# A change to a kernel

A Trainium2 kernel in Tile for eight cores. Each change is traced through the code before it is run; then its result is given, and at the end why.

## The inputs

From the reference program:

~~~python
kernel_name = 'mk_seq_preln_d1_jaxref_r4_24bb2b'
~~~

The reference program's inputs, by name, type and shape, before any split over the cores:

~~~text
L0_attn_x: bfloat16 [2, 2048, 256]
L0_attn_Wq: bfloat16 [256, 256]
L0_attn_Wk: bfloat16 [64, 256]
L0_attn_Wv: bfloat16 [64, 256]
L0_attn_Wg: bfloat16 [64, 256]
L0_attn_Wo: bfloat16 [256, 256]
L0_attn_q_gain: bfloat16 [16]
L0_attn_lambda_param: bfloat16 [16]
L0_ffn_gate_w: bfloat16 [16, 256]
L0_ffn_gate_b: bfloat16 [16]
L0_ffn_We1: bfloat16 [16, 256, 128]
L0_ffn_be1: bfloat16 [16, 128]
L0_ffn_We2: bfloat16 [16, 128, 256]
L0_ffn_be2: bfloat16 [16, 256]
L0_ffn_We3: bfloat16 [16, 256, 128]
L0_ffn_be3: bfloat16 [16, 128]
L0_ffn_ws1: bfloat16 [256, 256]
L0_ffn_bs1: bfloat16 [256]
L0_ffn_ws2: bfloat16 [256, 256]
L0_ffn_bs2: bfloat16 [256]
L0_ffn_ws3: bfloat16 [256, 256]
L0_ffn_bs3: bfloat16 [256]
~~~

## The kernel

This version passes the check below. Parts that the changes do not touch are left out, as marked.

~~~python
import math
import ml_dtypes
import numpy as np
import concourse.bass as bass
from concourse import mybir
from concourse.kernels.custom_comms.mesh import (
    tile_mesh_allgather_device,
    tile_mesh_alltoall_device,
)
F = mybir.dt.float32
B = mybir.dt.bfloat16
AF = mybir.ActivationFunctionType
ALU = mybir.AluOpType
AX = mybir.AxisListType
RG = [list(range(8))]
S = 2048
D = 256
NT = S // 128
# ... lines 19 to 25 left out
        "L0_attn_Wk": (heads, None),
        "L0_attn_Wv": (heads, None),
        "L0_attn_Wg": (heads, None),
        "L0_attn_q_gain": (heads,),
        "L0_attn_lambda_param": (heads,),
    }
def _tables():
    bf = ml_dtypes.bfloat16
    angles = (np.arange(0, 16, 2, dtype=np.float32) / np.float32(16)) * np.float32(math.pi)
    pos = np.arange(S, dtype=np.float32)
    radius = np.float32(1.0) / (np.float32(1.0) + pos[:, None] * np.float32(0.01))
    ang = (pos[:, None] * angles[None, :].astype(np.float32)).astype(np.float32)
    cos = radius * np.cos(ang.astype(np.float64)).astype(np.float32)
    sin = radius * np.sin(ang.astype(np.float64)).astype(np.float32)
    cc = np.concatenate([cos, cos], 1).reshape(NT, 128, 16).transpose(1, 0, 2)
    ss = np.concatenate([sin, -sin], 1).reshape(NT, 128, 16).transpose(1, 0, 2)
    rot = np.stack([cc, ss], 2).astype(np.float32)
    k = np.arange(128)
    ident = np.eye(128, dtype=np.float32)
    cmask = np.where(k[:, None] <= k[None, :], np.float32(3e38), np.float32(0))
    cst = np.concatenate([ident, cmask], 1).astype(bf)
    iblk = np.zeros((64, 4, 256), np.float32)
# ... lines 48 to 59 stand in the diff
    T = {k: nc.inline_tensor(v, name="tbl_" + k) for k, v in _tables().items()}
    x = ins["L0_attn_x"]
    I32 = mybir.dt.int32
    SC = 1.0 / math.sqrt(8.0)
    ISSUE = object()
    def rsqrt(pool, xin, shape, nm):
        y = pool.tile(shape, F, name=nm + "y")
        a = pool.tile(shape, F, name=nm + "a")
        nc.vector.tensor_scalar(a[:].bitcast(I32), xin[:].bitcast(I32), 1, None, op0=ALU.logical_shift_right)
        nc.vector.tensor_scalar(y[:].bitcast(I32), a[:].bitcast(I32), -1.0, float(0x5F3759DF), op0=ALU.mult, op1=ALU.add)
        for _ in range(2):
            nc.vector.tensor_tensor(a[:], y[:], y[:], op=ALU.mult)
            nc.vector.scalar_tensor_tensor(a[:], a[:], -0.5, xin[:], op0=ALU.mult, op1=ALU.mult)
            nc.vector.scalar_tensor_tensor(y[:], a[:], 1.5, y[:], op0=ALU.add, op1=ALU.mult)
        return y
    with (
        tc.sbuf_pool(name="const", bufs=1) as cp,
        tc.sbuf_pool(name="work", bufs=2) as wp,
        tc.sbuf_pool(name="ppool", bufs=12) as pp,
        tc.psum_pool(name="ps_s", bufs=3) as ps_s,
        tc.psum_pool(name="ps_m", bufs=1) as ps_m,
        tc.tile_pool(name="dram", bufs=1, space=bass.MemoryType.DRAM) as dp,
# ... lines 82 to 97 stand in the diff
            turn["i"] += 1
            i = turn["i"] % 2
# ... lines 100 to 113 stand in the diff
        xt = []
        for g in range(4):
            xt.append(cp.tile([128, 4, D], B, name=f"x{g}"))
        nc.sync.dma_start(out=xt[0][:, 0:2, :], in_=x[0, 0:256, :].rearrange("(t p) d -> p t d", p=128))
        nc.sync.dma_start(out=wall[64:80, :], in_=ins["L0_attn_Wk"][:, :])
        nc.sync.dma_start(out=wall[80:96, :], in_=ins["L0_attn_Wv"][:, :])
        nc.scalar.dma_start(out=wall[96:112, :], in_=ins["L0_attn_Wg"][:, :])
        nc.scalar.dma_start(out=cst[:], in_=T["cst"][:, :])
        ident = cst[:, 0:128]
        cmask = cst[:, 128:256]
        rot = cp.tile([128, NT, 2, 16], F, name="rot")
        nc.gpsimd.dma_start(out=rot[:], in_=T["rot"][:, :, :, :])
        nc.sync.dma_start(out=xt[0][:, 2:4, :], in_=x[0, 256:512, :].rearrange("(t p) d -> p t d", p=128))
        gl = cp.tile([128, 24], B, name="gl")
        nc.scalar.dma_start(out=gl[:, 0:4], in_=ins["L0_attn_q_gain"][:].partition_broadcast(128))
        nc.scalar.dma_start(out=gl[:, 4:8], in_=ins["L0_attn_lambda_param"][:].partition_broadcast(128))
        km = cp.tile([128, 2], F, name="km")
        nc.scalar.dma_start(out=km[:], in_=T["km"][:, :])
        warm = cp.tile([1, 2], F, name="warm")
        nc.vector.memset(warm[:], 0.0)
        nc.scalar.activation(warm[:, 1:2], warm[:, 0:1], AF.Exp)
# ... lines 135 to 138 left out
        ystage = []
        for g in range(4):
            t = cp.tile([128, 4, 128], B, name=f"yst{g}")
            nc.sync.dma_start(
                out=t[:, :, 64:128],
                in_=x[0, 512 * g : 512 * g + 512, bass.ds(rof, 64)].rearrange("(t p) d -> p t d", p=128),
            )
            ystage.append(t)
        we1 = cp.tile([128, 18, 2, 128], B, name="we1")
        we3 = cp.tile([128, 18, 2, 128], B, name="we3")
        we2 = cp.tile([128, 18, D], B, name="we2")
        lr1 = cp.tile([128, 18, 128], B, name="lr1")
        lr3 = cp.tile([128, 18, 128], B, name="lr3")
        won = cp.tile([128, 2, D], B, name="won")
        nc.sync.dma_start(out=won[:], in_=ins["L0_attn_Wo"][:, :].rearrange("(c n) k -> n c k", c=2))
        woi = cp.tile([128, 4, D], B, name="woi")
        nc.sync.dma_start(out=woi[64:128, :, :], in_=T["iblk"][:, :, :])
        gwn = cp.tile([16, D], B, name="gwn")
        nc.sync.dma_start(out=gwn[:], in_=ins["L0_ffn_gate_w"][:, :])
        for wt, lr, a, s in ((we1, lr1, "L0_ffn_We1", "L0_ffn_ws1"), (we3, lr3, "L0_ffn_We3", "L0_ffn_ws3")):
            for c in range(2):
                nc.sync.dma_start(out=wt[:, 0:16, c, :], in_=ins[a][:, 128 * c : 128 * c + 128, :].rearrange("e d i -> d e i"))
                nc.sync.dma_start(out=wt[:, 16:18, c, :], in_=ins[s][128 * c : 128 * c + 128, :].rearrange("d (e i) -> d e i", e=2))
            nc.sync.dma_start(out=lr[:, 0:16, :], in_=ins[a][:, 255, :].partition_broadcast(128))
# ... lines 163 to 168 stand in the diff
        nc.sync.dma_start(out=gl[:, 8:24], in_=ins["L0_ffn_gate_b"][:].partition_broadcast(128))
        wsum = cp.tile([112, 1], F, name="wsum")
        nc.vector.tensor_reduce(wsum[:], wall[:], axis=AX.X, op=ALU.add)
        wmean = cp.tile([112, 1], F, name="wmean")
        nc.vector.tensor_scalar(wmean[:], wsum[:], 1.0 / D, None, op0=ALU.mult)
        wc = cp.tile([112, D], B, name="wc")
        nc.vector.tensor_scalar(wc[:], wall[:], wmean[:, 0:1], None, op0=ALU.subtract)
# ... lines 176 to 182 stand in the diff
        nc.vector.tensor_copy(gain5[:, 0:4], gl[:, 0:4])
        lam8 = cp.tile([128, 8], F, name="lam8")
        nc.vector.memset(lam8[:], 1.0)
        nc.vector.tensor_copy(lam8[:, 4:8], gl[:, 4:8])
        QT, KA, KB, V = [], [], [], []
        qtoks, ktoks = [], []
        for g in range(4):
            qtok = cp.tile([128, 4, 128], B, name=f"qtok{g}")
            ktok = cp.tile([128, 4, 128], B, name=f"ktok{g}")
            vt = cp.tile([128, 4, 2, 9], B, name=f"v{g}")
            nc.gpsimd.memset(qtok[:], 0.0)
            nc.gpsimd.memset(ktok[:], 0.0)
            nc.gpsimd.memset(ktok[:].rearrange("p t (h r) -> p t h r", h=4)[:, :, :, 16:18], 1.0)
            nc.gpsimd.memset(vt[:, :, :, 8:9], 1.0)
            qtoks.append(qtok)
            ktoks.append(ktok)
            V.append(vt)
            QT.append(cp.tile([128, 512], B, name=f"QT{g}"))
            KA.append(cp.tile([128, 512], B, name=f"KA{g}"))
            KB.append(cp.tile([128, 512], B, name=f"KB{g}"))
        def prologue(g, t0, nt, first):
            xg = xt[g]
            nm = f"{g}_{t0}"
            xT = wp.tile([128, 2, 4, 128], B, name="xT")
            qk = wp.tile([128, 4, 112], F, name="qk")
# ... lines 208 to 236 stand in the diff
            rt = rot[:, 4 * g + t0 : 4 * g + t0 + nt, :, :]
            cs = rt[:, :, 0, :].unsqueeze(2).broadcast_to([128, nt, 5, 16])
            sn = rt[:, :, 1, :].unsqueeze(2)
            nc.gpsimd.tensor_tensor(qa[:, 0:nt], qv, cs, op=ALU.mult)
            nc.gpsimd.tensor_tensor(qb[:, 0:nt, :, 0:8], qv[:, :, :, 8:16], sn[:, :, :, 0:8].broadcast_to([128, nt, 5, 8]), op=ALU.mult)
            nc.gpsimd.tensor_tensor(qb[:, 0:nt, :, 8:16], qv[:, :, :, 0:8], sn[:, :, :, 8:16].broadcast_to([128, nt, 5, 8]), op=ALU.mult)
            nc.gpsimd.tensor_tensor(qa[:, 0:nt], qa[:, 0:nt], qb[:, 0:nt], op=ALU.add)
            vr = wp.tile([128, nt, 6], F, name=f"vr{nt}")
            ss = wp.tile([128, nt, 5], F, name=f"ss{nt}")
            nc.vector.tensor_scalar(vr[:, :, 5:6], mv[:, 0:nt, 1:2], 1e-5, None, op0=ALU.add)
            nc.vector.tensor_reduce(ss[:], sq[:, 0:nt, :].rearrange("p t (h r) -> p t h r", h=5), axis=AX.X, op=ALU.add)
            nc.vector.scalar_tensor_tensor(vr[:, :, 0:5], vr[:, :, 5:6].broadcast_to([128, nt, 5]), 16 * EPS_F, ss[:], op0=ALU.mult, op1=ALU.add)
# ... lines 249 to 285 stand in the diff
            ss = [ps_s.tile([128, 2, 512], F, name=f"s_{ci}_{j}_{hp}", tag="s") for hp in range(2)]
            for c in range(2):
                K = (KA if c == 0 else KB)[j // 4]
                for h in (2, 3, 0, 1):
                    nc.tensor.matmul(
                        ss[h // 2][:, h % 2, c * w : c * w + w],
                        K[32 * h : 32 * h + 32, kk],
                        QT[g][32 * h : 32 * h + 32, qs],
                        start=True,
# ... lines 295 to 316 stand in the diff
                        qb = (qlo - q0) // 128 + i
                        o = c * w + 128 * i
                        nc.tensor.matmul(
                            pvv[:, qb, c * 4 + h, :],
                            ps[h // 2][:, h % 2, o : o + 128],
                            V[j // 4][:, j % 4, c, :],
                            start=False,
                            stop=True,
                            skip_group_check=True,
                        )
        rcvs = {}
        def finish_chunk(ci, pvv):
            g, t0 = ci // 2, 2 * (ci % 2)
            rec = wp.tile([128, 2, 8, 1], F, name="rec")
            nc.vector.reciprocal(rec[:], pvv[:, :, :, 8:9])
            nc.vector.tensor_tensor(rec[:, :, :, 0], rec[:, :, :, 0], lam8[:].unsqueeze(1).broadcast_to([128, 2, 8]), op=ALU.mult)
            a = wp.tile([128, 2, 8, 8], F, name="a")
            nc.vector.tensor_tensor(a[:], pvv[:, :, :, 0:8], rec[:].broadcast_to([128, 2, 8, 8]), op=ALU.mult)
# ... lines 335 to 343 stand in the diff
                hf = ci % 2
                nc.vector.tensor_copy(snds[g][:, 4 * hf : 4 * hf + 4, :].rearrange("p s t -> p (s t)"), py[:, 0:256])
                if hf == 0:
                    return
                f, sd, hb = g, snds[g], 64
            else:
                sd = cp.tile([128, 8, 32], B, name=f"snd{ci}")
                nc.vector.tensor_copy(sd[:].rearrange("p s t -> p (s t)"), py[:, 0:256])
                f, hb = ci - 3, 32
            rcv = cp.tile([128, 8, hb], B, name=f"rcv{ci}")
            tile_mesh_alltoall_device(tc, rcv[:], sd[:], replica_groups=RG, stream="yx")
# ... lines 355 to 392 stand in the diff
            hb = C // 8
# ... lines 394 to 409 stand in the diff
            nc.vector.bn_stats(st[:], x2[:])
            mv = wp.tile([n, 2], F, name=f"mv2{n}")
            nc.vector.bn_aggr(mv[:], st[:])
            ve = wp.tile([n, 1], F, name=f"ve2{n}")
            nc.vector.tensor_scalar(ve[:], mv[:, 1:2], 1e-5, None, op0=ALU.add)
# ... lines 415 to 531 stand in the diff
                nc.sync.dma_start(
# ... lines 533 to 561 stand in the diff
            if ci not in pvs:
                pv = pvbank[:, 256 * (ci % 2) : 256 * (ci % 2) + 256]
                nc.vector.memset(pv[:, 0:144], 0.0)
# ... lines 565 to 590 stand in the diff
~~~

## The check

Each version is built for the chip and then run in the instruction-level simulator with its race detector on. The run must end, and the outputs must be finite and agree with the reference within bounds. A version can fail by a data race, a semaphore race, a deadlock, NaN or inf, wrong values, a read of memory that it has not written, or a refusal by the build. The simulator fills memory that was never written with NaN and refuses most reads of bytes that still belong to an earlier tile. Tile gives a tile its slot at its first write; tiles of one tag take their slots in the order in which the code first writes them, while other ready work may be reordered; a deadlock over slots is found when the kernel is built.

## Change 1, to the kernel above

~~~diff
--- before.py
+++ after.py
@@ -48,12 +48,15 @@
     for r in range(4):
         for i in range(64):
             iblk[i, r, 64 * r + i] = 1
+    sel = np.zeros((16, 16, 128), np.float32)
+    for e in range(16):
+        sel[e, e, :] = 1
     km = np.zeros((128, 2), np.float32)
     for p in range(128):
         q = p % 32
         km[p, 0] = 1.0 if (q < 8 or q == 16) else 0.0
         km[p, 1] = 1.0 if (8 <= q < 16 or q == 17) else 0.0
-    return dict(rot=np.ascontiguousarray(rot), cst=cst, iblk=iblk.astype(bf), km=km)
+    return dict(sel=sel.astype(bf), rot=np.ascontiguousarray(rot), cst=cst, iblk=iblk.astype(bf), km=km)
 def kernel(tc, ins, outs):
     nc = tc.nc
     out = outs[0]
@@ -82,16 +85,7 @@
     ):
         pvbank = ps_m.tile([128, 512], F, name="pvbank")
         mbank = ps_m.tile([128, 512], F, name="mbank")
-        turn = {"i": 0, "last": None}
-        def chain(inst):
-            if turn["last"] is not None:
-                tc.add_manual_dep(
-                    inst.ins,
-                    turn["last"].name,
-                    mybir.DependencyInfo(mybir.DependencyClass.NoSync, mybir.DependencyReason.DATA),
-                    reason="accumulation groups of one bank stay apart",
-                )
-            turn["last"] = inst.ins
+        turn = {"i": 0}
         def slot(name, s=False):
             if s:
                 return ps_s.tile([128, 1024], F, name=name, tag="s")[:, 0:256]
@@ -100,14 +94,6 @@
             return mbank[:, 256 * i : 256 * i + 256]
         def slotb(name, s=False):
             return slot(name, s).bitcast(B)
-        def mm(in_s, *args, **kw):
-            i = nc.tensor.matmul(*args, **kw)
-            if not in_s:
-                chain(i)
-        def tr(in_s, *args):
-            i = nc.tensor.transpose(*args)
-            if not in_s:
-                chain(i)
         wall = cp.tile([112, D], B, name="wall")
         nc.scalar.dma_start(out=wall[0:64, :], in_=ins["L0_attn_Wq"][:, :])
         cst = cp.tile([128, 256], B, name="cst")
@@ -163,6 +149,8 @@
             nc.sync.dma_start(out=lr[:, 16:18, :], in_=ins[s][255, :].rearrange("(e i) -> e i", e=2).partition_broadcast(128))
         nc.sync.dma_start(out=we2[:, 0:16, :], in_=ins["L0_ffn_We2"][:, :, :].rearrange("e i d -> i e d"))
         nc.sync.dma_start(out=we2[:, 16:18, :], in_=ins["L0_ffn_ws2"][:, :].rearrange("(e i) d -> i e d", e=2))
+        sel = cp.tile([16, 16, 128], B, name="sel")
+        nc.sync.dma_start(out=sel[:], in_=T["sel"][:, :, :])
         be2 = cp.tile([17, D], B, name="be2")
         nc.sync.dma_start(out=be2[0:16, :], in_=ins["L0_ffn_be2"][:, :])
         nc.sync.dma_start(out=be2[16:17, :], in_=ins["L0_ffn_bs2"][:].rearrange("(o d) -> o d", o=1))
@@ -176,7 +164,7 @@
         wT = cp.tile([128, 2, 112], B, name="wT")
         pw = slotb("pw", True)
         for c in range(2):
-            tr(True, pw[:, 128 * c : 128 * c + 112], wc[:, 128 * c : 128 * c + 128], ident[0:112, 0:112])
+            nc.tensor.transpose(pw[:, 128 * c : 128 * c + 112], wc[:, 128 * c : 128 * c + 128], ident[0:112, 0:112])
         nc.vector.tensor_copy(wT[:], pw[:, 0:256].rearrange("p (c o) -> p c o", c=2)[:, :, 0:112])
         gain5 = cp.tile([128, 5], F, name="gain5")
         nc.vector.memset(gain5[:], 1.0)
@@ -208,29 +196,40 @@
             sq = wp.tile([128, 4, 80], F, name="sq")
             st = wp.tile([128, 4, 6], F, name="st")
             mv = wp.tile([128, 4, 2], F, name="mv")
-            for u in range(0, nt, 2):
+            us = range(0, nt, 2)
+            yield len(us), 0
+            pxs = []
+            for u in us:
                 px = slotb(f"px{nm}_{u}", first)
                 for i in range(2):
                     for c in range(2):
                         o = (c * 2 + i) * 128
-                        tr(first, px[:, o : o + 128], xg[:, t0 + u + i, 128 * c : 128 * c + 128], ident)
+                        nc.tensor.transpose(px[:, o : o + 128], xg[:, t0 + u + i, 128 * c : 128 * c + 128], ident)
+                pxs.append(px)
+            yield None
+            for u, px in zip(us, pxs):
                 nc.vector.tensor_copy(xT[:, :, u : u + 2, :], px.rearrange("p (c t n) -> p c t n", c=2, t=2))
-                yield
+            for t in range(nt):
+                nc.vector.bn_stats(st[:, t, :], xg[:, t0 + t, :])
+                nc.vector.bn_aggr(mv[:, t, :], st[:, t, :])
+            yield len(us), 0
+            pqs = []
+            for u in us:
                 pq = slot(f"pq{nm}_{u}", first)
                 pqv = pq[:, 0:224].rearrange("p (t o) -> p t o", t=2)
                 for i in range(2):
                     for c in range(2):
-                        mm(first, pqv[:, i, :], xT[:, c, u + i, :], wT[:, c, :], start=(c == 0), stop=(c == 1))
+                        nc.tensor.matmul(pqv[:, i, :], xT[:, c, u + i, :], wT[:, c, :], start=(c == 0), stop=(c == 1))
+                pqs.append(pqv)
+            yield None
+            for u, pqv in zip(us, pqs):
                 if first:
                     nc.scalar.copy(qk[:, u : u + 2, :], pqv)
                     nc.scalar.activation(sq[:, u : u + 2, :], pqv[:, :, 0:80], AF.Square)
                 else:
                     nc.vector.tensor_copy(qk[:, u : u + 2, :], pqv)
-                    nc.gpsimd.tensor_tensor(sq[:, u : u + 2, :], qk[:, u : u + 2, 0:80], qk[:, u : u + 2, 0:80], op=ALU.mult)
-                for i in range(2):
-                    nc.vector.bn_stats(st[:, u + i, :], xg[:, t0 + u + i, :])
-                    nc.vector.bn_aggr(mv[:, u + i, :], st[:, u + i, :])
-                yield
+            if not first:
+                nc.gpsimd.tensor_tensor(sq[:, 0:nt, :], qk[:, 0:nt, 0:80], qk[:, 0:nt, 0:80], op=ALU.mult)
             qa = wp.tile([128, 4, 5, 16], F, name="qa")
             qb = wp.tile([128, 4, 5, 16], F, name="qb")
             qv = qk[:, 0:nt, 0:80].rearrange("p t (h r) -> p t h r", h=5)
@@ -249,37 +248,41 @@
             rr = rsqrt(wp, vr, [128, nt, 6], f"rr{nt}")
             rg = wp.tile([128, nt, 5], F, name=f"rg{nt}")
             nc.vector.scalar_tensor_tensor(rg[:], rr[:, :, 0:5], 4.0, gain5[:].unsqueeze(1).broadcast_to([128, nt, 5]), op0=ALU.mult, op1=ALU.mult)
-            yield
             qd = qtoks[g][:, t0 : t0 + nt, :].rearrange("p t (h r) -> p t h r", h=4)[:, :, :, 0:16]
             kd = ktoks[g][:, t0 : t0 + nt, :].rearrange("p t (h r) -> p t h r", h=4)[:, :, :, 0:16]
             nc.vector.tensor_tensor(qd, qa[:, 0:nt, 0:4, :], rg[:, :, 0:4].unsqueeze(3).broadcast_to([128, nt, 4, 16]), op=ALU.mult)
             nc.vector.tensor_tensor(
                 kd, qa[:, 0:nt, 4:5, :].broadcast_to([128, nt, 4, 16]), rg[:, :, 4:5].unsqueeze(3).broadcast_to([128, nt, 4, 16]), op=ALU.mult
             )
-            for u in range(0, nt, 2):
+            vg = wp.tile([128, nt, 32], F, name=f"vg{nt}")
+            nc.vector.tensor_tensor(vg[:], qk[:, 0:nt, 80:112], rr[:, :, 5:6].broadcast_to([128, nt, 32]), op=ALU.mult)
+            yield len(us), 0 if first else 2
+            pks = []
+            for u in us:
                 pk = slotb(f"pk{nm}_{u}", first)
                 for i in range(2):
-                    tr(first, pk[:, 128 * i : 128 * i + 128], qtoks[g][:, t0 + u + i, :], ident)
-                    tr(first, pk[:, 256 + 128 * i : 384 + 128 * i], ktoks[g][:, t0 + u + i, :], ident)
+                    nc.tensor.transpose(pk[:, 128 * i : 128 * i + 128], qtoks[g][:, t0 + u + i, :], ident)
+                    nc.tensor.transpose(pk[:, 256 + 128 * i : 384 + 128 * i], ktoks[g][:, t0 + u + i, :], ident)
+                pks.append(pk)
+            yield None
+            for u, pk in zip(us, pks):
                 o = 128 * (t0 + u)
                 nc.vector.tensor_copy(QT[g][:, o : o + 256], pk[:, 0:256])
                 nc.vector.tensor_scalar(KA[g][:, o : o + 256], pk[:, 256:512], km[:, 0:1], None, op0=ALU.mult)
                 nc.vector.tensor_scalar(KB[g][:, o : o + 256], pk[:, 256:512], km[:, 1:2], None, op0=ALU.mult)
-                yield
-            vg = wp.tile([128, nt, 32], F, name=f"vg{nt}")
-            nc.vector.tensor_tensor(vg[:], qk[:, 0:nt, 80:112], rr[:, :, 5:6].broadcast_to([128, nt, 32]), op=ALU.mult)
             eg = wp.tile([128, nt, 16], F, name=f"eg{nt}")
             nc.scalar.activation(eg[:], vg[:, :, 16:32], AF.Tanh, scale=0.5)
             for c in range(2):
                 nc.vector.scalar_tensor_tensor(
                     V[g][:, t0 : t0 + nt, c, 0:8], eg[:, :, 8 * c : 8 * c + 8], 1.0, vg[:, :, 8 * c : 8 * c + 8], op0=ALU.add, op1=ALU.mult
                 )
-            yield
         snds = {}
-        def qk_exp(ci, j):
+        def geom(ci, j):
             q0 = 256 * ci
             qlo = max(q0, 128 * j)
-            w = q0 + 256 - qlo
+            return q0, qlo, q0 + 256 - qlo
+        def qk_mm(ci, j):
+            q0, qlo, w = geom(ci, j)
             g = q0 // 512
             kk = slice((j % 4) * 128, (j % 4) * 128 + 128)
             qs = slice(qlo - 512 * g, qlo - 512 * g + w)
@@ -295,22 +298,20 @@
                         stop=True,
                         tile_position=(32 * h, 0),
                     )
-            ps = []
-            for hp in range(2):
-                p = pp.tile([128, 2, 512], B, name=f"p_{ci}_{j}_{hp}", tag="p")
-                nc.scalar.activation(p[:, :, 0 : 2 * w], ss[hp][:, :, 0 : 2 * w], AF.Exp, scale=SC)
-                if 128 * j >= q0:
-                    pm = p[:, :, 0 : 2 * w].rearrange("p b (c w) -> p b c w", c=2)
-                    for b in range(2):
-                        nc.vector.tensor_tensor(
-                            pm[:, b, :, 0:128], pm[:, b, :, 0:128], cmask.unsqueeze(1).broadcast_to([128, 2, 128]), op=ALU.min
-                        )
-                ps.append(p)
-            return ps
+            return ss
+        def exp_mask(ci, j, hp, ss):
+            q0, qlo, w = geom(ci, j)
+            p = pp.tile([128, 2, 512], B, name=f"p_{ci}_{j}_{hp}", tag="p")
+            nc.scalar.activation(p[:, :, 0 : 2 * w], ss[hp][:, :, 0 : 2 * w], AF.Exp, scale=SC)
+            if 128 * j >= q0:
+                pm = p[:, :, 0 : 2 * w].rearrange("p b (c w) -> p b c w", c=2)
+                for b in range(2):
+                    nc.vector.tensor_tensor(
+                        pm[:, b, :, 0:128], pm[:, b, :, 0:128], cmask.unsqueeze(1).broadcast_to([128, 2, 128]), op=ALU.min
+                    )
+            return p
         def pv_mm(ci, j, ps, pvv):
-            q0 = 256 * ci
-            qlo = max(q0, 128 * j)
-            w = q0 + 256 - qlo
+            q0, qlo, w = geom(ci, j)
             for h in range(4):
                 for c in range(2):
                     for i in range(w // 128):
@@ -335,9 +336,11 @@
             yv = ystage[g][:, t0 : t0 + 2, 0:64].rearrange("p q (h r) -> p q h r", h=4)
             nc.vector.tensor_tensor(yv[:, :, :, 0:8], a[:, :, 0:4, :], a[:, :, 4:8, :], op=ALU.subtract)
             nc.vector.tensor_tensor(yv[:, :, :, 8:16], a[:, :, 0:4, :], a[:, :, 4:8, :], op=ALU.add)
+            yield 1, 1
             py = slotb(f"py{ci}")
             for i in range(2):
-                tr(False, py[:, 128 * i : 128 * i + 128], ystage[g][:, t0 + i, :], ident)
+                nc.tensor.transpose(py[:, 128 * i : 128 * i + 128], ystage[g][:, t0 + i, :], ident)
+            yield None
             if ci < 6:
                 if ci % 2 == 0:
                     snds[g] = cp.tile([128, 8, 64], B, name=f"snd{ci}")
@@ -355,38 +358,43 @@
             rcvs[f] = rcv
         W = {}
         def weights():
+            lg = cp.tile([16, 1], F, name="lg")
+            nc.vector.tensor_copy(lg[:], gwn[:, 255:256])
+            gwc = cp.tile([16, D], B, name="gwc")
+            nc.vector.tensor_scalar(gwc[:], gwn[:], lg[:], None, op0=ALU.subtract)
+            gT = cp.tile([128, 2, 16], B, name="gT")
+            W["gT"] = gT
+            W["gb"] = cp.tile([128, 16], F, name="gb")
+            nc.vector.tensor_copy(W["gb"][:], gl[:, 8:24])
+            for rp in range(2):
+                yield 1, 0
+                po = slotb(f"po{rp}")
+                for r in range(2):
+                    for c in range(2):
+                        o = r * 256 + c * 128
+                        nc.tensor.transpose(po[0:64, o : o + 128], won[:, c, 64 * (2 * rp + r) : 64 * (2 * rp + r) + 64], ident)
+                yield None
+                nc.vector.tensor_scalar(
+                    woi[0:64, 2 * rp : 2 * rp + 2, :], po[0:64, :].rearrange("p (r n) -> p r n", r=2), 0.5, None, op0=ALU.mult
+                )
+            yield 1, 0
+            pb = slotb("pb")
+            for c in range(2):
+                nc.tensor.transpose(pb[:, 64 * c : 64 * c + 16], gwc[:, 128 * c : 128 * c + 128], ident[0:16, 0:16])
+            yield None
+            nc.vector.tensor_copy(gT[:], pb[:, 0:128].rearrange("p (c e) -> p c e", c=2)[:, :, 0:16])
             for wt, lr, bi, bsx in ((we1, lr1, "L0_ffn_be1", "L0_ffn_bs1"), (we3, lr3, "L0_ffn_be3", "L0_ffn_bs3")):
                 for e in range(0, 18, 2):
                     nc.gpsimd.tensor_tensor(
                         wt[:, e : e + 2], wt[:, e : e + 2], lr[:, e : e + 2, :].unsqueeze(2).broadcast_to([128, 2, 2, 128]), op=ALU.subtract
                     )
+                    if e % 4 == 2:
+                        yield 0, 1
+                        yield None
                 nc.sync.dma_start(out=wt[127:128, 0:16, 1, :], in_=ins[bi][:, :].unsqueeze(0))
                 nc.sync.dma_start(out=wt[127:128, 16:18, 1, :], in_=ins[bsx][:].rearrange("(o e i) -> o e i", o=1, e=2))
             nc.gpsimd.tensor_scalar(we2[:, 16:18, :], we2[:, 16:18, :], 0.5, None, op0=ALU.mult)
             nc.gpsimd.tensor_scalar(be2[:], be2[:], 2.0, None, op0=ALU.mult)
-            lg = cp.tile([16, 1], F, name="lg")
-            nc.vector.tensor_copy(lg[:], gwn[:, 255:256])
-            gwc = cp.tile([16, D], B, name="gwc")
-            nc.vector.tensor_scalar(gwc[:], gwn[:], lg[:], None, op0=ALU.subtract)
-            pb = slotb("pb")
-            for c in range(2):
-                tr(False, pb[:, 64 * c : 64 * c + 16], gwc[:, 128 * c : 128 * c + 128], ident[0:16, 0:16])
-            gT = cp.tile([128, 2, 16], B, name="gT")
-            nc.vector.tensor_copy(gT[:], pb[:, 0:128].rearrange("p (c e) -> p c e", c=2)[:, :, 0:16])
-            W["gT"] = gT
-            W["gb"] = cp.tile([128, 16], F, name="gb")
-            nc.vector.tensor_copy(W["gb"][:], gl[:, 8:24])
-            yield
-            for rp in range(2):
-                po = slotb(f"po{rp}")
-                for r in range(2):
-                    for c in range(2):
-                        o = r * 256 + c * 128
-                        tr(False, po[0:64, o : o + 128], won[:, c, 64 * (2 * rp + r) : 64 * (2 * rp + r) + 64], ident)
-                nc.vector.tensor_scalar(
-                    woi[0:64, 2 * rp : 2 * rp + 2, :], po[0:64, :].rearrange("p (r n) -> p r n", r=2), 0.5, None, op0=ALU.mult
-                )
-                yield
         def ffn(f, last):
             rcv = rcvs[f]
             q0, C = (512 * f, 512) if f < 3 else (1536 + 256 * (f - 3), 256)
@@ -394,16 +402,17 @@
             n = 2 * hb
             gT, gb = W["gT"], W["gb"]
             nm = f"{f}"
-            px = slot(f"fx{nm}", last)
+            yield 1, 0
+            px = slot(f"fx{nm}")
             for r in range(4):
-                mm(
-                    last,
+                nc.tensor.matmul(
                     px[0:n, 0:D],
                     rcv[:, 2 * r : 2 * r + 2, :].rearrange("p b t -> p (b t)"),
                     woi[:, r, :],
                     start=(r == 0),
                     stop=(r == 3),
                 )
+            yield None
             x2 = wp.tile([n, D], F, name=f"x2{n}")
             nc.vector.tensor_copy(x2[:], px[0:n, 0:D])
             st = wp.tile([n, 6], F, name=f"st2{n}")
@@ -415,117 +424,158 @@
             rs = rsqrt(wp, ve, [n, 1], f"rs{n}")
             xn = wp.tile([n, D], B, name=f"xn2{n}")
             nc.vector.tensor_scalar(xn[:, 0:255], x2[:, 0:255], mv[:, 0:1], rs[:], op0=ALU.subtract, op1=ALU.mult)
-            nc.gpsimd.memset(xn[:, 255:256], 1.0)
-            yield
-            pt = slotb(f"ft{nm}", last)
+            nc.vector.memset(xn[:, 255:256], 1.0)
+            yield 1, 2
+            pt = slotb(f"ft{nm}")
             for c in range(2):
-                tr(last, pt[:, 128 * c : 128 * c + n], xn[:, 128 * c : 128 * c + 128], ident[0:n, 0:n])
+                nc.tensor.transpose(pt[:, 128 * c : 128 * c + n], xn[:, 128 * c : 128 * c + 128], ident[0:n, 0:n])
+            yield None
             xT = wp.tile([128, 2, n], B, name=f"xT2{n}")
             nc.vector.tensor_copy(xT[:], pt[:, 0:256].rearrange("p (c t) -> p c t", c=2)[:, :, 0:n])
-            pg = slot(f"fg{nm}", last)
+            yield 1, 0
+            pg = slot(f"fg{nm}")
             for c in range(2):
-                mm(last, pg[0:n, 0:16], xT[:, c, :], gT[:, c, :], start=(c == 0), stop=(c == 1))
-            yield
+                nc.tensor.matmul(pg[0:n, 0:16], xT[:, c, :], gT[:, c, :], start=(c == 0), stop=(c == 1))
+            yield None
             mx = wp.tile([n, 1], F, name=f"mx{n}")
             nc.vector.tensor_reduce(mx[:], pg[0:n, 0:16], axis=AX.X, op=ALU.max)
             sh = wp.tile([n, 16], F, name=f"sh{n}")
             nc.vector.tensor_scalar(sh[:], pg[0:n, 0:16], mx[:, 0:1], None, op0=ALU.subtract)
-            ex = wp.tile([n, 16], F, name=f"ex{n}")
-            se = wp.tile([n, 1], F, name=f"se{n}")
-            nc.scalar.activation(ex[:], sh[:], AF.Exp, accum_out=se[:])
-            ri = wp.tile([n, 1], F, name=f"ri{n}")
-            nc.vector.reciprocal(ri[:], se[:])
-            og = wp.tile([n, 16], F, name=f"og{n}")
-            nc.vector.tensor_scalar(og[:], ex[:], ri[:, 0:1], None, op0=ALU.mult)
-            sc = wp.tile([n, 16], F, name=f"sc{n}")
-            nc.vector.tensor_tensor(sc[:], og[:], gb[0:n, :], op=ALU.add)
-            yield
-            sv = sc[:].rearrange("p (g a b) -> p g a b", g=4, a=2)
-            pm = wp.tile([n, 4, 2], F, name=f"pm{n}")
-            nc.vector.tensor_reduce(pm[:], sv, axis=AX.X, op=ALU.max)
-            gs = wp.tile([n, 4, 2], F, name=f"gs{n}")
-            nc.vector.tensor_reduce(gs[:], sv, axis=AX.X, op=ALU.add)
-            cr = wp.tile([n, 4, 1], F, name=f"cr{n}")
-            nc.vector.tensor_tensor(cr[:], pm[:, :, 0:1], pm[:, :, 1:2], op=ALU.add)
-            nc.vector.tensor_tensor(cr[:], cr[:], gs[:, :, 0:1], op=ALU.max)
-            g8 = wp.tile([n, 8], F, name=f"g8{n}")
-            nc.vector.memset(g8[:, 4:8], -1e30)
-            nc.vector.tensor_tensor(g8[:, 0:4].unsqueeze(2), cr[:], gs[:, :, 1:2], op=ALU.max)
-            yield
-            t8 = wp.tile([n, 8], F, name=f"t8{n}")
-            nc.vector.max(t8[:], g8[:])
-            kp = wp.tile([n, 4], F, name=f"kp{n}")
-            nc.vector.tensor_scalar(kp[:], g8[:, 0:4], t8[:, 1:2], -1e30, op0=ALU.is_lt, op1=ALU.mult)
-            sm = wp.tile([n, 16], F, name=f"sm{n}")
-            nc.vector.tensor_tensor(
-                sm[:].rearrange("p (g a) -> p g a", g=4),
-                sc[:].rearrange("p (g a) -> p g a", g=4),
-                kp[:].unsqueeze(2).broadcast_to([n, 4, 4]),
-                op=ALU.add,
-            )
-            s8 = wp.tile([n, 8], F, name=f"s8{n}")
-            nc.vector.max(s8[:], sm[:])
-            cb = wp.tile([n, 17], B, name=f"cb{n}")
-            nc.vector.memset(cb[:, 16:17], 0.5)
-            cf = wp.tile([n, 16], F, name=f"cf{n}")
-            nc.vector.tensor_scalar(cf[:], sm[:], s8[:, 1:2], 0.5, op0=ALU.is_ge, op1=ALU.mult)
-            nc.vector.tensor_tensor(cb[:, 0:16], cf[:], og[:], op=ALU.mult)
-            pc = slotb(f"fc{nm}", last)
-            tr(last, pc[0:17, 0:n], cb[:], ident[0:n, 0:n])
+            hT = wp.tile([128, 18, n], B, name=f"hT{n}")
             cT = wp.tile([17, n], B, name=f"cT{n}")
-            nc.vector.tensor_copy(cT[:], pc[0:17, 0:n])
-            cd = dp.tile([16, n], B, name=f"cd{nm}")
-            nc.sync.dma_start(out=cd[:], in_=cT[0:16, :])
-            cbb = wp.tile([128, 16, n], B, name=f"cbb{n}")
-            nc.sync.dma_start(out=cbb[:], in_=cd[:].partition_broadcast(128))
-            yield
-            hT = wp.tile([128, 18, n], B, name=f"hT{n}")
-            k = (512 if last else 256) // n
-            parts = [(0, 18)] if last else ([(0, 6), (6, 12), (12, 18)] if n == 128 else [(0, 8), (8, 18)])
-            def down(a, b):
-                po = slot(f"fo{nm}_{a}", last)
-                if a == 0:
-                    mm(last, po[0:n, 0:D], cT[:], be2[:], start=True, stop=False)
-                for e in range(a, b):
-                    mm(last, po[0:n, 0:D], hT[:, e, :], we2[:, e, :], start=(e == a and a > 0), stop=(e == b - 1))
-                if b == 18:
-                    ot = cp.tile([n, D], B, name=f"ot{nm}")
-                    nc.vector.tensor_tensor(ot[:], po[0:n, 0:D], x2[:], op=ALU.add)
-                    return ot
-                nc.vector.tensor_tensor(x2[:], po[0:n, 0:D], x2[:], op=ALU.add)
-            for e0 in range(0, 18, k):
-                ne = min(k, 18 - e0)
-                w = ne * n
-                if last:
-                    s = ps_s.tile([128, 2, 512], F, name=f"sf_{e0}", tag="s")
-                    ph = [s[:, 0, 0:w], s[:, 1, 0:w]]
-                else:
-                    ph = [None, None]
+            def gate():
+                ex = wp.tile([n, 16], F, name=f"ex{n}")
+                se = wp.tile([n, 1], F, name=f"se{n}")
+                nc.scalar.activation(ex[:], sh[:], AF.Exp, accum_out=se[:])
+                ri = wp.tile([n, 1], F, name=f"ri{n}")
+                nc.vector.reciprocal(ri[:], se[:])
+                og = wp.tile([n, 16], F, name=f"og{n}")
+                nc.vector.tensor_scalar(og[:], ex[:], ri[:, 0:1], None, op0=ALU.mult)
+                sc = wp.tile([n, 16], F, name=f"sc{n}")
+                nc.vector.scalar_tensor_tensor(sc[:], ex[:], ri[:, 0:1], gb[0:n, :], op0=ALU.mult, op1=ALU.add)
+                sv = sc[:].rearrange("p (g a b) -> p g a b", g=4, a=2)
+                pm = wp.tile([n, 4, 2], F, name=f"pm{n}")
+                nc.vector.tensor_reduce(pm[:], sv, axis=AX.X, op=ALU.max)
+                gs = wp.tile([n, 4, 2], F, name=f"gs{n}")
+                nc.vector.tensor_reduce(gs[:], sv, axis=AX.X, op=ALU.add)
+                cr = wp.tile([n, 4, 1], F, name=f"cr{n}")
+                nc.vector.tensor_tensor(cr[:], pm[:, :, 0:1], pm[:, :, 1:2], op=ALU.add)
+                nc.vector.tensor_tensor(cr[:], cr[:], gs[:, :, 0:1], op=ALU.max)
+                g8 = wp.tile([n, 8], F, name=f"g8{n}")
+                nc.vector.memset(g8[:, 4:8], -1e30)
+                nc.vector.tensor_tensor(g8[:, 0:4].unsqueeze(2), cr[:], gs[:, :, 1:2], op=ALU.max)
+                t8 = wp.tile([n, 8], F, name=f"t8{n}")
+                nc.vector.max(t8[:], g8[:])
+                kp = wp.tile([n, 4], F, name=f"kp{n}")
+                nc.vector.tensor_scalar(kp[:], g8[:, 0:4], t8[:, 1:2], -1e30, op0=ALU.is_lt, op1=ALU.mult)
+                sm = wp.tile([n, 16], F, name=f"sm{n}")
+                nc.vector.tensor_tensor(
+                    sm[:].rearrange("p (g a) -> p g a", g=4),
+                    sc[:].rearrange("p (g a) -> p g a", g=4),
+                    kp[:].unsqueeze(2).broadcast_to([n, 4, 4]),
+                    op=ALU.add,
+                )
+                s8 = wp.tile([n, 8], F, name=f"s8{n}")
+                nc.vector.max(s8[:], sm[:])
+                cb = wp.tile([n, 17], B, name=f"cb{n}")
+                nc.vector.memset(cb[:, 16:17], 0.5)
+                cf = wp.tile([n, 16], F, name=f"cf{n}")
+                nc.vector.tensor_scalar(cf[:], sm[:], s8[:, 1:2], 0.5, op0=ALU.is_ge, op1=ALU.mult)
+                nc.vector.tensor_tensor(cb[:, 0:16], cf[:], og[:], op=ALU.mult)
+                return cb
+            def up(e0, ne, ph):
                 for a, wt in enumerate((we1, we3)):
-                    if not last:
-                        ph[a] = slot(f"h{a}_{nm}_{e0}")[:, 0:w]
                     for e in range(ne):
                         for c in range(2):
-                            mm(last, ph[a][:, e * n : e * n + n], wt[:, e0 + e, c, :], xT[:, c, :], start=(c == 0), stop=(c == 1))
-                    if a == 0:
-                        he = wp.tile([128, 512], F, name="he")
-                        nc.scalar.activation(he[:, 0:w], ph[0], AF.Tanh, scale=0.5)
-                        hu = wp.tile([128, 512], B, name="hu")
-                        nc.vector.scalar_tensor_tensor(hu[:, 0:w], he[:, 0:w], 1.0, ph[0], op0=ALU.add, op1=ALU.mult)
-                        yield
-                dst = hT[:, e0 : e0 + ne, :].rearrange("p e t -> p (e t)")
-                if e0 >= 16:
-                    nc.vector.tensor_tensor(dst, hu[:, 0:w], ph[1], op=ALU.mult)
-                else:
-                    hv = wp.tile([128, 512], B, name="hv")
-                    nc.vector.tensor_tensor(hv[:, 0:w], hu[:, 0:w], ph[1], op=ALU.mult)
-                    eng = nc.vector if last else nc.gpsimd
-                    eng.tensor_tensor(dst, hv[:, 0:w], cbb[:, e0 : e0 + ne, :].rearrange("p e t -> p (e t)"), op=ALU.mult)
-                yield
-                if parts and e0 >= parts[0][1] and parts[0][1] < 18:
-                    down(*parts.pop(0))
-                    yield
-            ot = down(*parts.pop(0))
+                            nc.tensor.matmul(ph[a][:, e * n : e * n + n], wt[:, e0 + e, c, :], xT[:, c, :], start=(c == 0), stop=(c == 1))
+            def post(e0, ne, ph):
+                w = ne * n
+                he = wp.tile([128, 512], F, name="he")
+                nc.scalar.activation(he[:, 0:w], ph[0], AF.Tanh, scale=0.5)
+                hu = wp.tile([128, 512], B, name="hu")
+                nc.vector.scalar_tensor_tensor(hu[:, 0:w], he[:, 0:w], 1.0, ph[0], op0=ALU.add, op1=ALU.mult)
+                nc.vector.tensor_tensor(hT[:, e0 : e0 + ne, :].rearrange("p e t -> p (e t)"), hu[:, 0:w], ph[1], op=ALU.mult)
+            def down(po, a, b):
+                if a == 0:
+                    nc.tensor.matmul(po[0:n, 0:D], cT[:], be2[:], start=True, stop=False)
+                for e in range(a, b):
+                    nc.tensor.matmul(po[0:n, 0:D], hT[:, e, :], we2[:, e, :], start=(e == a and a > 0), stop=(e == b - 1))
+            if last:
+                cb = gate()
+                big = [ps_s.tile([128, 2, 512], F, name=f"sf_{e0}", tag="s") for e0 in range(2)]
+                batches = [(0, 8, [big[0][:, a, :] for a in range(2)]), (8, 8, [big[1][:, a, :] for a in range(2)])]
+                sl = slot("f4s")
+                batches.append((16, 2, [sl[:, 0 : 2 * n], sl[:, 2 * n : 4 * n]]))
+                for bt in batches:
+                    up(*bt)
+                    post(*bt)
+                yield 1, 0
+                pc = slotb(f"fc{nm}")
+                nc.tensor.transpose(pc[0:17, 0:n], cb[:], ident[0:n, 0:n])
+                nc.vector.tensor_copy(cT[:], pc[0:17, 0:n])
+                cbig = ps_s.tile([128, 16, n], F, name="cbig", tag="s")
+                for e in range(16):
+                    nc.tensor.matmul(cbig[:, e, :], sel[:, e, :], cT[0:16, :], start=True, stop=True)
+                for e in (0, 8):
+                    nc.vector.tensor_tensor(hT[:, e : e + 8, :], hT[:, e : e + 8, :], cbig[:, e : e + 8, :], op=ALU.mult)
+                po = slot(f"fo{nm}")
+                down(po, 0, 18)
+                yield None
+            else:
+                k = 256 // n
+                todo = list(range(0, 18, k))
+                parts = [(0, 6), (6, 12), (12, 18)] if n == 128 else [(0, 8), (8, 18)]
+                cbb = wp.tile([128, 16, n], B, name=f"cbb{n}")
+                done = 0
+                step = 0
+                def comb(hi):
+                    for e in range(done, hi, k):
+                        h = hT[:, e : e + k, :].rearrange("p e t -> p (e t)")
+                        nc.gpsimd.tensor_tensor(h, h, cbb[:, e : e + k, :].rearrange("p e t -> p (e t)"), op=ALU.mult)
+                pc = cb = None
+                while todo or parts:
+                    step += 1
+                    if parts and step > 9 and done >= parts[0][1]:
+                        yield 1, 0
+                        a, b = parts.pop(0)
+                        po = slot(f"fo{nm}_{a}")
+                        down(po, a, b)
+                        yield None
+                        if b == 18:
+                            break
+                        nc.vector.tensor_tensor(x2[:], po[0:n, 0:D], x2[:], op=ALU.add)
+                        continue
+                    if step == 5:
+                        yield 1, 0
+                        pc = slotb(f"fc{nm}")
+                        nc.tensor.transpose(pc[0:17, 0:n], cb[:], ident[0:n, 0:n])
+                        yield None
+                        nc.vector.tensor_copy(cT[:], pc[0:17, 0:n])
+                        cd = dp.tile([16, n], B, name=f"cd{nm}")
+                        nc.sync.dma_start(out=cd[:], in_=cT[0:16, :])
+                        nc.sync.dma_start(out=cbb[:], in_=cd[:].partition_broadcast(128))
+                        continue
+                    if not todo:
+                        yield 0, 1
+                        yield None
+                        if step >= 7:
+                            comb(16)
+                            done = 18
+                        continue
+                    yield 2, 0
+                    e0 = todo.pop(0)
+                    ne = min(k, 18 - e0)
+                    ph = [slot(f"h{a}_{nm}_{e0}")[:, 0 : ne * n] for a in range(2)]
+                    up(e0, ne, ph)
+                    yield None
+                    post(e0, ne, ph)
+                    if step == 1:
+                        cb = gate()
+                    if step >= 7:
+                        comb(min(16, e0 + ne))
+                        done = e0 + ne
+            ot = cp.tile([n, D], B, name=f"ot{nm}")
+            nc.vector.tensor_tensor(ot[:], po[0:n, 0:D], x2[:], op=ALU.add)
             al = cp.tile([n, 8, D], B, name=f"al{nm}")
             tile_mesh_allgather_device(tc, al[:], ot[:], "R p f -> S p R f", replica_groups=RG, stream="out")
             for b in range(2):
@@ -533,29 +583,7 @@
                     out=out[b, q0 : q0 + C, :].rearrange("(r t) d -> t r d", r=8),
                     in_=al[hb * b : hb * b + hb, :, :],
                 )
-            yield
-        def drain(*gens):
-            gens = list(gens)
-            while gens:
-                for gnr in list(gens):
-                    if next(gnr, ISSUE) is ISSUE:
-                        gens.remove(gnr)
-        drain(prologue(0, 0, 2, True), prologue(0, 2, 2, True))
         units = [(ci, j) for ci in range(8) for j in range(2 * ci + 2)]
-        plan = [
-            (0, 5, lambda: prologue(1, 0, 4, False), 8),
-            (6, 12, weights, 3),
-            (7, 18, lambda: prologue(2, 0, 4, False), 8),
-            (11, 26, lambda: ffn(0, False), 30),
-            (27, 40, lambda: prologue(3, 0, 4, False), 8),
-            (26, 42, lambda: ffn(1, False), 30),
-            (46, 57, lambda: ffn(2, False), 30),
-            (60, 72, lambda: ffn(3, False), 22),
-        ]
-        state = []
-        for a, b, fac, n in plan:
-            state.append([a, b, fac, n, 0, None])
-        pend = None
         pvs = {}
         def do_pv(u):
             ci, j, ps = u
@@ -565,26 +593,75 @@
                 pvs[ci] = pv[:, 0:144].rearrange("p (q h v) -> p q h v", q=2, h=8)
             pv_mm(ci, j, ps, pvs[ci])
             if j == 2 * ci + 1:
-                finish_chunk(ci, pvs[ci])
-        for ui, (ci, j) in enumerate(units):
-            ps = qk_exp(ci, j)
-            if pend is not None:
-                do_pv(pend)
-            pend = (ci, j, ps)
-            for s in state:
-                a, b, fac, n, done, gnr = s
-                if ui < a or done is None:
-                    continue
-                if gnr is None:
-                    gnr = s[5] = fac()
-                want = math.ceil(n * (ui - a + 1) / (b - a + 1))
-                while s[4] is not None and (s[4] < want or ui >= b):
-                    if next(gnr, ISSUE) is ISSUE:
-                        s[4] = None
-                    else:
-                        s[4] += 1
-        do_pv(pend)
-        for s in state:
-            if s[4] is not None:
-                drain(s[5] if s[5] is not None else s[2]())
-        drain(ffn(4, True))
+                return finish_chunk(ci, pvs[ci])
+        class Filler:
+            def __init__(self, gen):
+                self.gen, self.open, self.dead = gen, False, False
+                self.go()
+            def go(self):
+                v = next(self.gen, ISSUE)
+                if v is ISSUE:
+                    self.dead, self.open = True, False
+                elif v is None:
+                    self.open = True
+                else:
+                    self.open = False
+                    self.need, self.wait = v
+        active = []
+        def close_parts():
+            for f in active:
+                if f.open:
+                    f.go()
+            active[:] = [f for f in active if not f.dead]
+        def open_parts():
+            budget = 2
+            for f in active:
+                if f.wait > 0:
+                    f.wait -= 1
+                elif f.need <= budget:
+                    budget -= f.need
+                    f.go()
+            active[:] = [f for f in active if not f.dead]
+        def run_all():
+            while active:
+                close_parts()
+                open_parts()
+        plan = {
+            4: [weights],
+            9: [lambda: prologue(2, 0, 4, False)],
+            18: [lambda: ffn(0, False)],
+            30: [lambda: prologue(3, 0, 4, False)],
+            36: [lambda: ffn(1, False)],
+            46: [lambda: ffn(2, False)],
+            59: [lambda: ffn(3, False)],
+        }
+        with tc.manual_schedule(engines={mybir.EngineType.PE, mybir.EngineType.Activation}):
+            active += [Filler(prologue(0, 0, 2, True)), Filler(prologue(0, 2, 2, True))]
+            run_all()
+            active.append(Filler(prologue(1, 0, 4, False)))
+            open_parts()
+            close_parts()
+            open_parts()
+            close_parts()
+            pend = None
+            s_next = qk_mm(*units[0])
+            for ui, (ci, j) in enumerate(units):
+                cur = s_next
+                p0 = exp_mask(ci, j, 0, cur)
+                close_parts()
+                if ui + 1 < len(units):
+                    s_next = qk_mm(*units[ui + 1])
+                if pend is not None:
+                    fin = do_pv(pend)
+                    if fin is not None:
+                        active.insert(0, Filler(fin))
+                for fac in plan.get(ui, []):
+                    active.append(Filler(fac()))
+                open_parts()
+                p1 = exp_mask(ci, j, 1, cur)
+                pend = (ci, j, [p0, p1])
+            run_all()
+            active.append(Filler(do_pv(pend)))
+            run_all()
+            active.append(Filler(ffn(4, True)))
+            run_all()
~~~

### Trace

1. The hunks in order:
 - `_tables`: new `sel`, 16x16x128 bf16, loaded into a `[16, 16, 128]` tile of `cp` (4096 bytes per partition).
 - `chain`, `mm` and `tr` removed, with every manual dep between groups in `mbank`.
 - `pw`: a direct transpose.
 - `prologue`: yields become `(need, wait)` or `None`; all px, pq and pk slots of a phase are filled before they are consumed; `vg` moves up.
 - `qk_exp` splits into `qk_mm` and `exp_mask`, over tags "s" (3 slots) and "p" (12).
 - `finish_chunk` becomes a generator around `py`.
 - `weights`: reordered, with yields inside the subtraction loops.
 - `ffn`: `gate`, `up`, `post`, `down`, `comb`; the last one uses `sel` and `cbig`.
 - Driver: `Filler`, `open_parts`, `close_parts`, a new `plan`, and `manual_schedule` for PE and Activation.

2. Removed chain. Question: can groups in `mbank` now interleave, so that one `start=True` clears another's written bits? The Trainium skill's page on PSUM says a first matmul clears the bits of the whole 2 KiB bank in its quadrants. PE is now listed in `manual_schedule`, so it keeps the code's order, and every group (`fx` r=0..3, `pq` c=0..1, `down` a..b) is emitted between two yields without another matmul inside. The groups stay whole.

3. Tag "s". Unit 0 first-writes ss[1], then ss[0] (`for h in (2, 3, 0, 1)`). At ui=0 `p0` reads ss[0]; then `qk_mm(units[1])` takes the third slot and one freed slot. Four tiles, three slots: the fourth waits for an exp of the current unit, either `p0` or `p1`. Neither exp waits for a later PE instruction, since its scores were traced one trip earlier. No cycle. Tag "p": about four are live of 12.

4. Last FFN: `big` takes two "s" tiles, `cbig` `[128,16,64]` F is 4 KiB, the third. `sel[:, e, :]` is 16x128 and `cT[0:16, :]` is 16x64, both bf16 in SBUF at partition 0; each output is 256 bytes inside a bank. The multiply into `hT` has one PSUM input. `sel` is written by the DMA from `T["sel"]`. Legal.

5. With trace order now decided by the fillers, each consumer must be traced after its producer. Unit offsets: ci=0 at 0, 1 at 2, 2 at 6, 3 at 12, 4 at 20, 5 at 30, 6 at 42, 7 at 56. In trip ui the order is `p0`, `close_parts()`, `qk_mm(*units[ui + 1])`, `do_pv`, plan, `open_parts()`, `p1`. So QT[1] must be written by the close of ui=5, QT[2] by that of ui=19, QT[3] by that of ui=41.

6. Prologue 1: two phases run before the loop, then it stands at `(2, 2)`. Wait becomes 1 at ui=0, 0 at ui=1, pk opens at ui=2, and QT[1] is written at the close of ui=3. In time.

7. Weights, from ui=4: po0 at 4, po1 at 5, pb at 6; the first `(0, 1)` arrives at the close of ui=7. Each such yield takes two trips, and there are eight (e=2,6,10,14 twice): 7, 9, ..., 21, ending at the close of ui=23.

8. Prologue 2, added at ui=9: px at 9, pq at 10, `(2, 2)` at the close of 11, wait 0 after ui=12. At ui=13 the fin of chunk 2 (inserted first at ui=12 with wait 1) takes one of the budget of 2, so pk opens at 14 and QT[2] is written at the close of 15. In time.

9. ffn(0), added at ui=18: does `up` read `we1`/`we3` before the subtraction is traced? fx opens at 18; `(1, 2)` at the close of 19; wait 0 after 20; ft at 21 beside fin 3; fg at 22; step 1 `(2, 0)` at the close of 23, opened in 23. `weights` stands earlier in `active` and ends at that same close. The subtraction, we2 and be2 scalings are traced first. That closes, narrowly.

10. ffn(0) on from there: n=128, k=2, nine batches, three parts. Step s opens at ui=22+s while the budget allows: step 5 (fc) at 27, step 7 at 29 with `comb(12)`, step 8 at 30. Fin 4 is inserted at ui=30 (unit 29 is pending then), with wait 1; at ui=31 it takes 1, so step 9 (need 2) is put off to 32. Step 10 (down 0..6) at 33, step 11 (6..12) at 34. For (12, 18) `done` is 16, so step 12 is the last batch at 35, and step 13 is the last down at 36. ffn(0) finishes at the close of 37.

11. Prologue 3 is appended at ui=30, behind ffn(0), with `yield len(us), 0`, so need 2.
 - ui=30, 32, 35: ffn(0) spends 2.
 - ui=31: fin 4 spends 1, leaving 1.
 - ui=33, 34, 36: ffn(0) spends 1, leaving 1; `f.need <= budget` is 2 <= 1, false.
 So it first opens at ui=37. At ui=36 the new ffn(1) with need 1 takes the remaining unit.

12. From there: px at 37; close of 38 copies xT, pq at 38; close of 39 runs the rotation and stops at `yield len(us), 0 if first else 2`, which is `(2, 2)`. The open of 39 makes the wait 1, that of 40 makes it 0. The pk transposes can open only in `open_parts()` of ui=41, and `nc.vector.tensor_copy(QT[g][:, o : o + 256], pk[:, 0:256])` follows at the close of ui=42.

13. Does anything need QT[3] earlier? At ui=41, before `open_parts()`, `s_next = qk_mm(*units[42])` is unit (6, 0): q0=1536, g=3, and the matmuls read `QT[g][32 * h : 32 * h + 32, qs]` with qs 0:256. No printed line writes QT[3] before this: it is made by `cp.tile([128, 512], B, name=f"QT{g}")` with no memset. Tile sees the read before any write, so no dependency on the later copy can hold it back; PE also keeps code order, which puts the pk transposes behind these matmuls.

14. Could the count be off by one in the kernel's favour? Finishing needs the close of ui=41, so pk open at 40 and first opening at 36. At 36 step 13 holds one unit. Without the fin 4 block at ui=31 it would just fit; that block follows from `active.insert(0, Filler(fin))` and from wait 1. The miss is one trip, but it is fixed in Python, independent of timing.

15. Remaining: ffn(1) waits for rcvs[1], set at the close of 22. The order of `comb` against `down` holds, since `done >= parts[0][1]` gates each part.

16. Weighing: step 13 is certain on every schedule, because trace order is fixed by the loop. The read of QT[3] meets bytes never written. It might surface at build as an unallocated tile or a stuck scheduler, but its nature is an unwritten read. The forecast is a failure by reading memory before its first write.

Verdict before the run: it reads memory that it has not written, or goes out of bounds (chance of passing: 7 in 100).

### Result

The version read memory that it had not written, or went out of bounds.

~~~text
concourse.bass_interp.WorkerFailure: Worker process crashed during simulation: 1 (exit code 1), 2 (exit code 1), 3 (exit code 1), 4 (exit code 1), 5 (exit code 1), 6 (exit code 1), 7 (exit code 1), 8 (exit code 1)
Worker 1 raised RuntimeError: Attempt to read data for sbuf tensor QT3_234 (id: 57) accessed memory that's uninitialized
(The other workers' errors are in this exception's `raised`, and on stderr.)
~~~

## Trying a fix

Steps 11 to 13 already found this fault. Worker 1's `QT3_234` is `QT[3]`: first opened at ui=37, prologue 3 fills it only at the close of ui=42, after `qk_mm(*units[42])` in trip 41 has read it. The plan must add this prologue earlier.

~~~diff
--- before.py
+++ after.py
@@ -630,6 +630,6 @@
             4: [weights],
             9: [lambda: prologue(2, 0, 4, False)],
+            17: [lambda: prologue(3, 0, 4, False)],
             18: [lambda: ffn(0, False)],
-            30: [lambda: prologue(3, 0, 4, False)],
             36: [lambda: ffn(1, False)],
             46: [lambda: ffn(2, False)],
~~~

Added at ui=17, ahead of ffn(0), prologue 3 opens px at 17 and pq at 18, yields to fin 3 at 21, opens pk at 22 and writes QT[3] at the close of 23. ffn(0) moves back two trips, its step 1 to 25 and its end to the close of 39, still after `weights`. The slot counts and space are unchanged. The remaining risk is a slot deadlock, a race or wrong values in the rewritten FFN that the crash hid. Chance of passing: 80 in 100.

The patched version passed the check.

The run confirms that adding prologue 3 at ui=17 removes the read before the write, and it showed no second fault; the patched version was not run on a chip. The patch cures the fault by placement: it adds no manual dependency, but the writes of QT[3] are now traced before the matmuls that read it, so Tile can make these wait. It gives up the late slot of prologue 3 and ffn(0)'s start at ui=18, which moves to 19. `open_parts` still checks no deadline, so a later edit of `plan` can bring the miss back.

## Why change 1 failed

The deciding rule is that Tile takes dependencies from the accesses traced so far: a read traced before every write of its bytes has no producer to wait for, and `QT{g}` has no memset to stand in for one. Before the change, `ui >= b` with `(27, 40, ...)` forced that prologue to finish at ui=40, two trips before its first reader. The shared budget has no such deadline.

A chip would be harmed (not run): no instruction fills QT[3] first, so unit (6, 0) would score leftover bytes.

The trace in hindsight. The forecast was right. Steps 11 to 13 decided it, and they hold. Recounted, step 14's margin holds too: without fin 4's unit at ui=31, ffn(0) would open its last part at 35 and prologue 3 its first at 36, in time. The result settles step 16's doubt: the build went through and the simulator reported the read. Steps 2 and 13 assume that `manual_schedule` keeps PE in code order, which no printed line defines; step 13 needs less, since the read is traced before any write. The patched version passed with only the plan entry of prologue 3 moved, which fits that reading.

To carry over. When generators share a per-trip budget, run the schedule by hand up to the deadline of each tile, and check that a filler with the larger need is not passed over trip after trip until a consumer is traced before the write that fills its tile.
